# A change to a kernel

A Trainium2 kernel in raw Bass. Each change is traced through the code before it is run; then its result is given, and at the end why.

## The inputs

From the reference program:

~~~python
kernel_name = 'mk_conv_attn_hybrid_d4_conv_nhwc256_r4_23a715'
~~~

The reference program's inputs, by name, type and shape:

~~~text
x: float32 [4, 16, 16, 64]
L0_conv_wq: float32 [64, 8]
L0_conv_bq: float32 [8]
L0_conv_wk: float32 [64, 8]
L0_conv_bk: float32 [8]
L0_conv_wv: float32 [64, 64]
L0_conv_bv: float32 [64]
L0_conv_wo: float32 [64, 64]
L0_conv_bo: float32 [64]
L1_conv_wq: float32 [64, 64]
L1_conv_bq: float32 [64]
L1_conv_wk: float32 [64, 64]
L1_conv_bk: float32 [64]
L1_conv_wv: float32 [64, 64]
L1_conv_bv: float32 [64]
L1_conv_rpb: float32 [8, 13, 13]
L2_ffn_Wr: float32 [64, 8]
L2_ffn_br: float32 [8]
L2_ffn_W1: float32 [8, 64, 128]
L2_ffn_b1: float32 [8, 128]
L2_ffn_W2: float32 [8, 128, 64]
L2_ffn_b2: float32 [8, 64]
L2_ffn_gamma: float32 [64]
L2_ffn_beta: float32 [64]
L3_attn_att_w: float32 [192]
L3_attn_z_w: float32 [64, 128]
L3_attn_z_b: float32 [64]
L3_attn_r_w: float32 [64, 128]
L3_attn_r_b: float32 [64]
L3_attn_f_w: float32 [64, 128]
L3_attn_f_b: float32 [64]
L3_ffn_gate_w: float32 [64, 8]
L3_ffn_gate_b: float32 [8]
L3_ffn_w1: float32 [8, 64, 256]
L3_ffn_b1: float32 [8, 256]
L3_ffn_w2: float32 [8, 256, 64]
L3_ffn_b2: float32 [8, 64]
~~~

## The kernel

This version passes the check below. Parts that the changes do not touch are left out, as marked.

~~~python
from contextlib import ExitStack
import numpy as np
import concourse.bass as bass
from concourse import mybir
P = 128
B, HW, C = 4, 16, 64
N = HW * HW
TB = N // P
T = B * TB
C1 = C + 1
D0 = C // 8
# ... lines 12 to 22 stand in the diff
QUAD = 4
LAG = 3
PE_HEADS = (1, 4, 7)
E2, F2, TOPK = 8, 128, 2
CAP2 = float(-(-B * N * 5 // (4 * E2)))
E3, F3 = 8, 256
CAP3 = -(-B * N * 5 // (4 * E3))
SLOTS = E3 * CAP3
PAIRS = E3 // 2
TILES = SLOTS // P
GROUPS = ((0, 2), (2, 3), (3, 5))
# ... lines 34 to 42 left out
def columns(*pairs):
    at, where = 0, {}
    for name, width in pairs:
        where[name] = slice(at, at + width)
# ... lines 47 to 56 stand in the diff
        def sb(name, shape, dt=F32):
            return ctx.enter_context(nc.sbuf_tensor(name, shape, dt))
        sems = {}
        def sem(name):
            if name not in sems:
# ... lines 62 to 76 stand in the diff
            at = taken.get(id(mem), 0)
            size = int(np.prod(shape[1:]))
            taken[id(mem)] = at + size
            v = mem[0:shape[0], at:at + size]
            if len(shape) == 3:
                return v.rearrange("p (a b) -> p a b", a=shape[1])
            return v.rearrange("p (a b c) -> p a b c", a=shape[1], b=shape[2]) if len(shape) == 4 else v
        def view16(mem, *shape):
            at = taken.get(id(mem), 0)
            size = int(np.prod(shape[1:])) // 2
            taken[id(mem)] = at + size
            v = mem[0:shape[0], at:at + size].bitcast(BF16)
            if len(shape) == 3:
                return v.rearrange("p (a b) -> p a b", a=shape[1])
            return v.rearrange("p (a b c) -> p a b c", a=shape[1], b=shape[2]) if len(shape) == 4 else v
        biasQb = view16(half_mem, P, NH, TB * SPAN)
# ... lines 93 to 95 left out
        bias_rest = bias_mem[:, 0:pb].rearrange("p (h s) -> p h s", h=len(PE_HEADS))
        bias_part = bias_mem[:, pb:pb * 5 // 2].bitcast(BF16).rearrange("p (i h s) -> p i h s", i=3, h=len(PE_HEADS))
        mhalf = sb("mhalf", [P, T])
        ident = Cs[:, CST["ident"]]
# ... lines 100 to 109 left out
        X1 = sb("X1", [P, T, C])
        gn_st = sb("gn_st", [C, B, 6])
        gn_e = sb("gn_e", [C1, B, 2])
        gn_g = sb("gn_g", [C, 3 * B])
        gn_sq = sb("gn_sq", [C, B])
        gn_v = sb("gn_v", [C, B])
# ... lines 116 to 126 stand in the diff
        U1 = view(mid_mem, P, 3, TB * SPAN)
        P1 = view(mid_mem, P, 2 * QUAD, TB * SPAN)
        CT1 = view(mid_mem, P, 2, 512)
# ... lines 130 to 134 left out
        LN_STEPS = [("a", TB * b, TB) for b in range(B)] + \
# ... lines 136 to 143 left out
        XN = {s: sb("XN" + s, [P, T, C1]) for s in "abc"}
        XF = {s: sb("XF" + s, [C1, B * N]) for s in "ab"}
# ... lines 146 to 154 left out
        WAs = sb("WAs", [C1, WA_W])
        W2A = view(half_mem, P, E2, C)
        msum = sb("msum", [C, B])
        mean2 = sb("mean2", [C1, B])
# ... lines 159 to 162 left out
        loads1 = sb("loads1", [B, B])
        ones4 = sb("ones4", [B, P])
# ... lines 165 to 192 left out
        prefixb = sb("prefixb", [P, P], BF16)
# ... lines 194 to 207 left out
        twice = sb("twice", [P, C], F32R)
# ... lines 209 to 212 left out
        y3 = view(mid_mem, P, T, C)
        sat3 = view(mid_mem, P, T, C)
        top3 = view(mid_mem, P, T, C)
# ... lines 216 to 223 stand in the diff
                engine.wait_ge(sem("xn_act"), B // 2 * ON_ACT.index((s, half)) + b % (B // 2) + 1)
# ... lines 225 to 248 stand in the diff
                for k in range(2):
                    sp.dma_start(o_t[b + k], Y6[:, TB * (b + k):TB * (b + k) + TB, :]) \
                        .then_inc(sem("out_stored"), 16)
            sp.wait_ge(sem("out_stored"), 16 * B)
        @block.sync
        def _(sp):
            sp.dma_start(XT[:, :], xt).then_inc(sem("xt_landed"), 16)
# ... lines 256 to 270 stand in the diff
            sp.dma_start(W3s[:, :, :], w3).then_inc(sem("w3_landed"), 16)
            sp.dma_start(W2B[:, :, :, :], w2b).then_inc(sem("w2b_landed"), 16)
            final(sp)
        @block.gpsimd
        def _(pool):
            for k, (tile, value) in enumerate([
                    (VX[:, :, C:C1], 1.0), (XN1[C:C1, :], 1.0), (mhalf[:, :], -0.5),
                    (gn_e[C:C1, :, 0], 0.0), (gn_e[C:C1, :, 1], LN_EPS),
                    (V1[:, :, :, HD:VW], 0.0), (V1[:, :, :, HD:HD + 1], 1.0)]):
                if k:
                    pool.wait_ge(sem("pool_const"), k)
# ... lines 282 to 287 stand in the diff
                pool.wait_ge(sem("gn_v"), group + 1)
                pool.tensor_tensor(gn_r[:, columns], gn_v[:, columns], mhalf[0:C, columns], ALU.pow) \
                    .then_inc(sem("gn_rstd"), 1)
                pool.wait_ge(sem("gn_rstd"), group + 1)
                pool.tensor_tensor(gn_nb[:, columns], negated_mean, gn_r[:, columns], ALU.mult).then_inc(sem("gn_nb"), 1)
            group_scale(0, slice(0, 1), gn_g[:, 2:3])
            pool.wait_ge(sem("biasK_landed"), 16)
# ... lines 295 to 318 stand in the diff
                pool.wait_ge(sem("ln_ve"), n + 1)
                pool.tensor_tensor(ln_rs[s][:, t], ln_ve[s][:, t], mhalf[:, t], ALU.pow).then_inc(sem("ln_rs"), 1)
                if (s, half) in ON_ACT:
                    pool.wait_ge(sem("ln_rs"), n + 1)
                    pool.wait_ge(sem("ln_nm"), ON_ACT.index((s, half)) + 1)
                    pool.tensor_tensor(ln_nb[s][:, t], ln_nm[s][:, t], ln_rs[s][:, t], ALU.mult) \
                        .then_inc(sem("ln_nb"), 1)
            for b in range(B):
                for h in range(NH):
                    pool.wait_ge(sem("nm1"), b * NH + h + 1)
                    if b >= 2:
                        pool.wait_ge(sem("s1"), (b - 2) * NH + h + 1)
                    pool.tensor_tensor(
                        diag1[:, b % 2, h, :].rearrange("p (q k) -> p q k", q=TB),
# ... lines 333 to 338 stand in the diff
                rstd("a", b)
            pool.wait_ge(sem("x2_done"), B)
            pool.iota(iota_f[:, :], [[1, SLOTS]], base=1, channel_multiplier=0,
                      allow_small_or_imprecise_dtypes=True).then_inc(sem("later_const"), 1)
# ... lines 343 to 354 left out
            pool.tensor_tensor(SD[:, :, :], ident.unsqueeze(1).to_broadcast([P, T, P]),
                               sid[:, :].unsqueeze(2).to_broadcast([P, T, P]), ALU.mult).then_inc(sem("sd"), 1)
            for h in range(2):
# ... lines 358 to 362 left out
                pool.tensor_tensor(Y6[:, t, :], y3[:, t, :], X5[:, t, :], ALU.add).then_inc(sem("sum3"), 1)
        @block.tensor
        def _(pe):
            def keep_warm(n, idle):
                for _ in range(n):
                    pe.matmul(idle[:, :].rearrange("p (k q) -> p k q", k=4), onesb[:, :],
                              onesb[:, :].unsqueeze(1).to_broadcast([P, 4, P]), start=True, stop=True)
            pe.wait_ge(sem("onesb"), 1)
# ... lines 371 to 375 left out
            pe.wait_ge(sem("w0_landed"), 16)
# ... lines 377 to 395 left out
            pe.wait_ge(sem("scaled"), 1)
# ... lines 397 to 419 left out
            def attend0(b):
                pe.wait_ge(sem("pt0"), b + 1)
                if b == 0:
                    pe.wait_ge(sem("pool_const"), 1)
                    pe.wait_ge(sem("vx"), 1)
                if b < 2:
                    pe.wait_ge(sem("g0"), b + 3)
                else:
                    pe.wait_ge(sem("x1"), b - 1)
                for q in range(TB):
                    for k in range(TB):
                        last = pe.matmul(bank[2 + b % 2][:, q * C1:q * C1 + C1], S_PT[:, b, k, q * P:q * P + P],
                                         VX[:, TB * b + k, :], start=(k == 0), stop=(k == TB - 1))
                last.then_inc(sem("o0"), 1)
# ... lines 434 to 462 stand in the diff
            scores0(1)
            attend0(0)
            scores0(2)
            turn_x1(0)
            turn_p0(1)
            scores0(3)
            pair(0, 0, 1)
            turn_p0(2)
            attend0(1)
            attend0(2)
# ... lines 473 to 537 stand in the diff
                for k in range(TB):
                    for g in range(QUAD):
                        h = QUAD * half + g
# ... lines 541 to 545 left out
            def turn1(b):
# ... lines 547 to 549 left out
                for q in range(TB):
                    for g in range(2):
                        j = q * 2 + g
# ... lines 553 to 566 stand in the diff
                if m >= NH and m % NH == 2:
                    turn1(m // NH - 1)
# ... lines 569 to 573 left out
            def self_attention_c(lhs, hand_on, warm, middle):
                for i in range(B + 5):
                    keep_warm(warm.get(i, 0), bank[7])
                    if 0 <= i - 2 < B:
# ... lines 578 to 581 left out
                        scores(b, lhs, XF["c"]).then_inc(sem("att_s"), 1)
# ... lines 583 to 594 left out
                    if 0 <= i - 4 < B:
# ... lines 596 to 599 left out
                        attend(b, XN["c"], C1).then_inc(sem("att_ct_p"), 1)
                    if i >= 5:
                        hand_on(i - 5)
            def attend_a(b):
                pe.wait_ge(sem("a_exp"), b + 1)
                if b == 0:
                    pe.wait_ge(sem("later_const"), 1)
# ... lines 607 to 627 left out
                        pe.wait_ge(sem("later_const"), 3)
# ... lines 629 to 637 left out
            pe.wait_ge(sem("mean2"), 1)
            pe.wait_ge(sem("wa_landed"), 16)
# ... lines 640 to 688 left out
            def hand_on_c(b):
# ... lines 690 to 694 left out
                for q in range(TB):
                    c = slice(b * N + q * P, b * N + q * P + P)
                    dst = bank[b % 2][:, q * 3 * C:(q + 1) * 3 * C]
# ... lines 698 to 720 left out
            pe.wait_ge(sem("later_const"), 8)
# ... lines 722 to 738 left out
                    pe.wait_ge(sem("onesb"), 2)
# ... lines 740 to 744 left out
            def turn_y(group):
                first, end = GROUPS[group]
                if group == 0:
                    pe.wait_ge(sem("sb"), 2)
# ... lines 749 to 753 left out
            def scatter(group):
                first, end = GROUPS[group]
                pe.wait_ge(sem("yl"), group + 1)
# ... lines 757 to 764 left out
            for q in range(PAIRS + 1):
# ... lines 766 to 780 left out
                if q >= 1:
# ... lines 782 to 790 left out
                    for k in range(2):
                        for r in range(2):
                            last = pe.matmul(bank[f % 2][r * C:r * C + C, 0:CAP3], W2B[:, 2 * f + r, k, :],
                                             H3[:, (2 * f + r) % 4, k, :], start=(k == 0), stop=(k == 1),
                                             skip_group_check=True)
# ... lines 796 to 810 left out
        def _(act):
            act.dma_start(W8[:, :], w8).then_inc(sem("w8_landed"), 16)
            act.dma_start(W0s[:, :], w0).then_inc(sem("w0_landed"), 16)
# ... lines 814 to 822 stand in the diff
            def exp0(b):
                act.wait_ge(sem("nm0"), b + 1)
# ... lines 825 to 828 left out
            def turned_p0(b):
                act.wait_ge(sem("pt0_p"), b + 1)
                act.activation(S_PT[:, b, :, :].rearrange("p k q -> p (k q)"), bank[6 + b % 2][:, :], ACT.Copy) \
# ... lines 832 to 843 stand in the diff
                .then_inc(sem("vx"), 1)
            turned_p0(0)
            exp0(1)
            exp0(2)
            turned_p0(1)
# ... lines 849 to 870 stand in the diff
                    else:
                        act.wait_ge(sem("u1"), by_dve(n) + 1)
                        act.activation(P1[:, n % (2 * QUAD), :], U1[:, n % 3, :], ACT.Exp).then_inc(sem("p1"), 1)
                m = n - LAG - 1
                if m >= 0 and m % NH == NH - 1:
                    b = m // NH
                    act.wait_ge(sem("av1"), (b + 1) * NH // QUAD)
                    if b >= 2:
                        act.wait_ge(sem("turn1"), b - 1)
                    act.activation(CT1[:, b % 2, :], bank[4 + b % 2][:, :], ACT.Copy).then_inc(sem("ct1"), 1)
            def apply_act(s, src, half):
                act.wait_ge(sem("ln_nb"), ON_ACT.index((s, half)) + 1)
# ... lines 883 to 919 left out
            for i in range(B + 1):
# ... lines 921 to 924 left out
                if i >= 1:
                    b = i - 1
                    act.wait_ge(sem("a_s"), b + 1)
                    act.activation(S_PT[:, b, :, :].rearrange("p k q -> p (k q)"), bank[4 + b % 2][:, :], ACT.Exp,
                                   scale=float(C) ** -0.5).then_inc(sem("a_exp"), 1)
# ... lines 930 to 943 left out
            act.wait_ge(sem("pool_const"), 3)
# ... lines 945 to 974 left out
                act.activation(SB[:, h * 512:h * 512 + 512], bank[6 + h][:, :], ACT.Copy).then_inc(sem("sb"), 1)
# ... lines 976 to 978 left out
            def y_high(group):
                first, end = GROUPS[group]
# ... lines 981 to 984 left out
            for q in range(PAIRS + 1):
                for e in range(2 * q, min(2 * q + 2, E3)):
# ... lines 987 to 989 left out
                    act.activation(H3[:, e % 4, 0, :], UP3[0][e % 2][:, 0:CAP3], ACT.Relu,
                                   bias=Cs[:, CST["fb1"]][:, 2 * e:2 * e + 1]).then_inc(sem("h3"), 1)
                if q == PAIRS - 1:
                    y_high(0)
                if q >= 1:
                    f = q - 1
                    act.wait_ge(sem("down3"), f + 1)
                    act.activation(YT[:, f * CAP3:f * CAP3 + CAP3], bank[f % 2][:, 0:CAP3], ACT.Identity,
                                   bias=Cs[:, CST["fb2"]][:, f:f + 1]).then_inc(sem("yt"), 1)
# ... lines 999 to 1009 left out
            for h in range(2):
# ... lines 1011 to 1015 left out
                act.activation(wild3[:, t, :], y3[:, t, :], ACT.Abs, scale=0.0).then_inc(sem("wild3"), 1)
        @block.vector
        def _(dve):
            steps = [0]
            def counted(ins):
                steps[0] += 1
                ins.then_inc(sem("vector_step"), 1)
                return steps[0]
            def then(ins):
                dve.wait_ge(sem("vector_step"), counted(ins))
            dve.memset(onesb[:, :], 1.0).then_inc(sem("onesb"), 1)
            dve.wait_ge(sem("onesb"), 1)
            dve.tensor_copy(onesf[:, :], onesb[:, :]).then_inc(sem("onesb"), 1)
# ... lines 1029 to 1034 left out
            def update0(b):
                v = bank[2 + b % 2][:, 0:TB * C1].rearrange("p (q c) -> p q c", q=TB)
                dve.wait_ge(sem("o0"), b + 1)
                then(dve.reciprocal(rden[:, TB * b:TB * b + TB], v[:, :, C]))
                if b == 0:
                    dve.wait_ge(sem("x_landed"), 16)
                for q in range(TB):
                    t = TB * b + q
                    last = dve.scalar_tensor_tensor(
                        out=X1[:, t, :], in0=v[:, q, 0:C], scalar=rden[:, t:t + 1],
                        in1=X[:, t, :], op0=ALU.mult, op1=ALU.add)
# ... lines 1046 to 1069 stand in the diff
            maximum0(2)
            dve.wait_ge(sem("vector_step"), group_stats(0))
            then(dve.bn_aggr(gn_e[0:C, 0, :], gn_st[:, 0, :]))
            dve.scalar_tensor_tensor(out=gn_e[0:C, 0, 1:2], in0=gn_e[0:C, 0, 0:1], scalar=gn_e[0:C, 0, 0:1],
                                     in1=gn_e[0:C, 0, 1:2], op0=ALU.mult, op1=ALU.add).then_inc(sem("gn_e"), 1)
            group_variance(0, 0, 1)
# ... lines 1076 to 1097 stand in the diff
                                  bank[n % 2][:, 0:TB * SPAN].rearrange("p (q k) -> p q k", q=TB),
                                  AX.X, ALU.max, negate=True).then_inc(sem("nm1"), 1)
            def biased(n):
                dve.wait_ge(sem("s1"), n + 1)
# ... lines 1102 to 1111 left out
            def finish1_divide(b):
                v = bank[6][:, :].rearrange("p (j g w) -> p j g w", j=2 * TB, g=4)
                dve.wait_ge(sem("vector_step"), steps[0])
# ... lines 1115 to 1123 left out
            def blocks_of(s, k):
                n = LN_STEPS.index((s, k * T // 2, T // 2) if s != "a" else (s, TB * k, TB))
                first, blocks = LN_STEPS[n][1:]
                return range(first, first + blocks), n + 1
            def moments(s, src, ready, count, k):
                dve.wait_ge(sem(ready), count)
# ... lines 1130 to 1132 left out
            def aggregate(s, k):
                blocks, n = blocks_of(s, k)
                t = slice(blocks[0], blocks[-1] + 1)
                dve.wait_ge(sem("vector_step"), steps[0])
# ... lines 1137 to 1140 left out
                dve.tensor_scalar(ln_ve[s][:, t], ln_mv[s][:, t, 1], LN_EPS, None, ALU.add).then_inc(sem("ln_ve"), 1)
# ... lines 1142 to 1147 left out
            def apply(s, src, k):
                blocks, n = blocks_of(s, k)
                dve.wait_ge(sem("ln_mv"), n)
                dve.wait_ge(sem("ln_rs"), n)
                for t in blocks:
                    last = dve.tensor_scalar(XN[s][:, t, 0:C], src[:, t, :], ln_mv[s][:, t, 0:1], ln_rs[s][:, t:t + 1],
# ... lines 1154 to 1166 stand in the diff
                        finish1_reciprocal(b)
                    if step == 3:
                        finish1_divide(b)
# ... lines 1170 to 1181 left out
            def maxima_c(b):
                dve.wait_ge(sem("att_s"), b + 1)
                t = slice(TB * b, TB * b + TB)
                rows = bank[4 + b % 2][:, :].rearrange("p (q k) -> p q k", q=TB)
                dve.tensor_reduce(nmaxc[:, t], rows, AX.X, ALU.max, negate=True).then_inc(sem("att_nm"), 1)
# ... lines 1187 to 1208 left out
            dve.tensor_scalar(mean2[0:C, :], msum[:, :], 1.0 / N, None, ALU.mult).then_inc(sem("mean2"), 1)
# ... lines 1210 to 1213 left out
            dve.tensor_scalar(lg[:, 1, :], lg[:, 0, :], col[:, 2:3], None, ALU.mult).then_inc(sem("r_rw"), 1)
# ... lines 1215 to 1224 left out
            dve.tensor_scalar(col[:, 6:7], lg[:, 6, 0:1], -1.0, None, ALU.mult).then_inc(sem("r_nm"), 1)
# ... lines 1226 to 1318 left out
            rows = bank[4][:, 0:T * E3].rearrange("p (t e) -> p t e", t=T)
# ... lines 1320 to 1325 left out
            first = Cs[:, CST["first"]].rearrange("p (t e) -> p t e", t=T)
# ... lines 1327 to 1336 left out
            dve.tensor_copy(twice[:, :], Cs[:, CST["twice"]]).then_inc(sem("xl"), 1)
# ... lines 1338 to 1344 left out
            dve.wait_ge(sem("later_const"), 9)
# ... lines 1346 to 1357 left out
            dve.wait_ge(sem("sb"), 2)
# ... lines 1359 to 1364 left out
            def y_low(group):
                first, end = GROUPS[group]
                j = slice(2 * first, 2 * end)
                dve.wait_ge(sem("yh"), group + 1)
                dve.tensor_tensor(YHL[:, j, 1, :], TURN_Y[group][:, 0:(end - first) * P].rearrange("p (j c) -> p j c", c=C),
                                  YHL[:, j, 0, :].bitcast(F32), ALU.subtract).then_inc(sem("yl"), 1)
            for e in range(E3):
# ... lines 1372 to 1374 left out
                dve.tensor_scalar(H3[:, e % 4, 1, :], UP3[1][e % 2][:, 0:CAP3],
                                  Cs[:, CST["fb1"]][:, 2 * e + 1:2 * e + 2], 0.0, ALU.add, ALU.max).then_inc(sem("h3_v"), 1)
# ... lines 1377 to 1407 left out
def pack(pairs, where, rows, width):
    a = np.zeros((rows, width), np.float32)
    for name, value in pairs.items():
        a[:value.shape[0], where[name]] = value
# ... lines 1412 to 1420 stand in the diff
    start = np.array([window_start(i) for i in range(HW)])
    n = np.arange(N)
    i, j = n // HW, n % HW
# ... lines 1424 to 1432 left out
def kernel(**inputs):
# ... lines 1434 to 1437 left out
    pair = np.zeros((C1, C), np.float32)
    for c in range(C):
        pair[c, c // 2 * 2:c // 2 * 2 + 2] = 0.5
    pair[C] = 1.0
    tile, side = np.divmod(np.arange(TILES)[None], 2)
    s = p[:, None] + P * tile
    cst = pack({
# ... lines 1445 to 1448 left out
        "rev": np.tile(np.arange(E3, 0, -1, dtype=np.float32), (P, T)),
        "first": np.tile(np.arange(E3, dtype=np.float32) * CAP3, (P, T)),
        "expert": np.tile(np.arange(E3, dtype=np.float32), (P, T)),
# ... lines 1452 to 1457 stand in the diff
                         with_bias(a["L0_conv_wk"], a["L0_conv_bk"]).T], 1)
    wvT = np.zeros((C1, C1), np.float32)
    wvT[:C] = with_bias(a["L0_conv_wv"], a["L0_conv_bv"]).T
# ... lines 1461 to 1469 stand in the diff
    y3 = np.zeros((C1, C1), np.float32)
    y3[np.arange(C), np.arange(C)] = att[2 * C:]
    y3[C, :C] = att[C:2 * C]
# ... lines 1473 to 1475 left out
    wa = pack({
        "w1": np.concatenate([a["L2_ffn_W1"].transpose(1, 0, 2).reshape(C, E2 * F2),
                              a["L2_ffn_b1"].reshape(1, E2 * F2)]),
        "wr": with_bias(a["L2_ffn_Wr"], a["L2_ffn_br"]),
        "b2": a["L2_ffn_b2"].T,
        "y3": y3,
# ... lines 1482 to 1487 stand in the diff
        "w3": np.tile(a["L3_ffn_w1"].transpose(1, 0, 2), (2, 1, 1)),
        "w2a": a["L2_ffn_W2"].transpose(1, 0, 2),
        "w2b": a["L3_ffn_w2"].reshape(E3, 2, P, C).transpose(2, 0, 1, 3),
# ... lines 1491 to 1500 left out
~~~

## The check

Each version is built for the chip and then run in the instruction-level simulator with its race detector on. The run must end, and the outputs must be finite and agree with the reference within bounds. A version can fail by a data race, a semaphore race, a deadlock, NaN or inf, wrong values, a read of memory that it has not written, or a refusal by the build. The simulator fills memory that was never written with NaN and refuses most reads of bytes that still belong to an earlier tile. The race detector takes semaphore waits and drains, with what follows from them, as order. Queue order serves between TensorE's matmuls and transposes, except in the row-tile case below; on another engine it does not order a compute instruction's write after an earlier compute instruction's read, whatever the distance. It also counts as data races, when nothing orders them, two engines on one PSUM bank and 32-partition quadrant, reads included; two matmuls from different row tiles of one tiling mode into one bank and quadrant; and two Pool instructions in which different Q7 cores both read or both write the same 16 partitions, the cores being counted from each operand's start partition. A wait on an engine's compute instruction covers its earlier compute instructions. Most reads of SBUF or PSUM bytes last written under another tensor's name are refused, padding included.

## Change 1, to the kernel above

~~~diff
--- before.py
+++ after.py
@@ -12,11 +12,10 @@
 NH, HD, WIN = 8, 8, 7
 SPAN = (P // HW + WIN // 2) * HW
 OFF = (0, N - SPAN)
-NT = 9
-KS = NT * HD
+GROUP = 32
 VW = 32
 MASKED = -1e30
-WARM = {"update": 2, "group": 4, "scale": 6, "start": 9, "weights": 2, "stacks": 8, "b_norm": 12, "logits": 2, "loads": 4, "routing": 10,
+WARM = {"start": 9, "weights": 2, "b_norm": 12, "logits": 2, "loads": 4, "routing": 10,
         "selection": 11, "c_norm": 34, "c_steps": {1: 1, 2: 3, 3: 3}, "a_steps": {3: 4},
         "d_norm": 18, "d_norm_2": 2, "first_expert": 5, "slots": 9}
 AHEAD = 3
@@ -47,10 +46,10 @@
         at += width
     return where, at
 CST, CST_W = columns(("ident", P), ("prefix", P), ("pair", C), ("unpair", C), ("rev", T * E3),
-                     ("first", T * E3), ("slot", 10), ("expert", T * E3), ("fb1", E3 * 2), ("twice", C), ("fb2", PAIRS))
-W0, W0_W = columns(("wvT", C1), ("wo", C), ("wqk1", 2 * C), ("wv1", C))
+                     ("first", T * E3), ("slot", 10), ("expert", T * E3), ("fb1", E3 * 2), ("twice", C), ("fb2", PAIRS), ("half", 2))
+W0, W0_W = columns(("wvT", C1), ("wo", C))
 WA, WA_W = columns(("w1", E2 * F2), ("wr", E2), ("b2", E2), ("y3", C1), ("gx", 3 * C), ("ga", 3 * C),
-                   ("gate", E3))
+                   ("gate", E3), ("wq1", P), ("wk1", P), ("wv1", C))
 def hybrid_kernel(nc, x, xt, w8, w0, wa, w3, w2a, w2b, cst, bias_q, bias_k, lnw, out):
     ctx = ExitStack()
     with ctx:
@@ -62,15 +61,14 @@
                 sems[name] = ctx.enter_context(nc.semaphore(name))
             return sems[name]
         bank = [ctx.enter_context(nc.psum_tensor(f"bank{i}", [P, 512], F32)) for i in range(8)]
-        qk_parts = nc.dram_tensor("qk_parts", (B, 5, 2 * C, N), BF16, kind="Internal").ap()
         W8 = sb("W8", [D0, 2 * C1])
         W0s = sb("W0s", [C1, W0_W])
         Cs = sb("Cs", [P, CST_W])
         identb = sb("identb", [P, P], BF16)
         onesb = sb("onesb", [P, P], BF16)
         bias_mem = sb("bias_mem", [P, 2 * NH * TB * SPAN])
-        mid_mem = sb("mid_mem", [P, 7232 + (2 * QUAD - 3) * TB * SPAN])
-        half_mem = sb("half_mem", [P, 4992])
+        mid_mem = sb("mid_mem", [P, 6208 + (2 * QUAD - 3) * TB * SPAN])
+        half_mem = sb("half_mem", [P, 3456])
         stack_mem = sb("stack_mem", [P, B * NH * N])
         taken = {}
         def view(mem, *shape):
@@ -116,11 +114,8 @@
         gn_r = sb("gn_r", [C, B])
         gn_nb = sb("gn_nb", [C, B])
         XN1 = sb("XN1", [C1, B * N])
-        qkr = view(mid_mem, P, B * N)
-        part = view16(half_mem, P, 3, B * N)
-        words = B * NH * N // 2
-        QS, KSt = [stack_mem[0:KS, k * words:(k + 1) * words].bitcast(BF16)
-                   .rearrange("r (b h n) -> r b h n", b=B, h=NH) for k in range(2)]
+        Q1 = view(stack_mem, P, B, N)
+        K1 = view(stack_mem, P, B, 2, N)
         V1 = view(mid_mem, P, T, NH, VW)
         nm1 = sb("nm1", [P, B, NH, TB], BF16)
         diag1 = view16(half_mem, P, 2, NH, TB * P)
@@ -216,8 +211,10 @@
         wild3 = view(mid_mem, P, T, C)
         Y6 = view(mid_mem, P, T, C)
         table = sb("table", [1, 1])
+        def on_pe(n):
+            return n >= NH and n % NH in PE_HEADS
         def by_dve(n):
-            return n - sum(k % NH in PE_HEADS for k in range(n))
+            return n - sum(on_pe(k) for k in range(n))
         def normed(engine, s, b):
             half = b // (B // 2)
             if (s, half) in ON_ACT:
@@ -225,24 +222,11 @@
             else:
                 others = sum((s, h) in ON_ACT for h in range(half))
                 engine.wait_ge(sem(s + "_xn"), b + 1 - B // 2 * others)
-        QK_BANK = (4, 6, 5, 4)
+        X1T_BANK = (0, 5, 6, 7)
         UP3 = ((bank[3], bank[4]), (bank[5], bank[2]))
         TURN_Y = (bank[6], bank[3], bank[4])
         block = ctx.enter_context(nc.Block())
         o_t = out.rearrange("b (q p) c -> b p q c", p=P)
-        def store_parts(queue, b, parts, at):
-            queue.wait_ge(sem("qk_part"), 2 * b + parts - 1)
-            queue.dma_start(qk_parts[b, at:at + parts].rearrange("i r n -> r i n"), part[:, 0:parts, b * N:b * N + N]) \
-                .then_inc(sem(f"parts_stored{b}"), 16)
-        def load_stack(queue, b, pieces):
-            queue.wait_ge(sem(f"parts_stored{b}"), 2 * 16)
-            for kind, piece in pieces:
-                side, stack = (0, QS) if kind == "queries" else (1, KSt)
-                first = 0 if kind == "queries" else piece
-                stack = stack[3 * HD * piece:3 * HD * piece + 3 * HD]
-                rows = qk_parts[b, first:first + 3].rearrange("i (d s h) n -> s (i d) (h n)", d=HD, s=2)[side]
-                queue.dma_start(stack[:, b, :, :].rearrange("r h n -> r (h n)"), rows) \
-                    .then_inc(sem(f"stack_landed{b}"), 16)
         def final(sp):
             for b in range(0, B, 2):
                 sp.wait_ge(sem("y6"), b + 2)
@@ -256,15 +240,8 @@
             sp.dma_start(Cs[:, :], cst).then_inc(sem("cst_landed"), 16)
             sp.dma_start(X[:, :, :], x.rearrange("b (q p) c -> p (b q) c", p=P)).then_inc(sem("x_landed"), 16)
             sp.dma_start(biasQ[:, :, :], bias_q).then_inc(sem("biasQ_landed"), 16)
+            sp.dma_start(WAs[:, :], wa).then_inc(sem("wa_landed"), 16)
             sp.dma_start(biasK[:, :, :], bias_k).then_inc(sem("biasK_landed"), 16)
-            sp.dma_start(WAs[:, :], wa).then_inc(sem("wa_landed"), 16)
-            store_parts(sp, 0, 2, 3)
-            store_parts(sp, 0, 3, 0)
-            load_stack(sp, 0, [("keys", 1), ("queries", 0), ("queries", 1)])
-            for b in range(1, B):
-                store_parts(sp, b, 2, 3)
-                store_parts(sp, b, 3, 0)
-                load_stack(sp, b, [(kind, piece) for piece in range(3) for kind in ("queries", "keys")])
             sp.wait_ge(sem("x2_done"), B)
             sp.dma_start(W2A[:, :, :], w2a).then_inc(sem("w2a_landed"), 16)
             sp.dma_start(gb[:, :, :], lnw.unsqueeze(0).to_broadcast([P, 2, C])).then_inc(sem("gb_landed"), 16)
@@ -282,6 +259,14 @@
                 pool.memset(tile, value).then_inc(sem("pool_const"), 1)
             pool.wait_ge(sem("cst_landed"), 16)
             pool.tensor_copy(identb[:, :], ident).then_inc(sem("pool_const"), 1)
+            for k, (tile, value) in enumerate([
+                    (XN["a"][:, :, C:C1], 1.0), (XN["c"][:, :, C:C1], 1.0), (XF["a"][C:C1, :], 1.0),
+                    (XF["b"][C:C1, :], 1.0),
+                    (mean2[C:C1, :], 1.0), (ones4[:, :], 1.0), (loads1[:, :], float(N))]):
+                if k:
+                    pool.wait_ge(sem("later_const"), k)
+                pool.memset(tile, value).then_inc(sem("later_const"), 1)
+            pool.tensor_copy(prefixb[:, :], Cs[:, CST["prefix"]]).then_inc(sem("later_const"), 1)
             pool.wait_ge(sem("biasQ_landed"), 16)
             pool.tensor_copy(biasQb[:, :, :], biasQ[:, :, :]).then_inc(sem("pool_const"), 1)
             def group_scale(group, columns, negated_mean):
@@ -295,24 +280,9 @@
             pool.wait_ge(sem("pool_const"), 9)
             some_heads = slice(PE_HEADS[0], NH, PE_HEADS[1] - PE_HEADS[0])
             pool.tensor_copy(bias_part[:, 0, :, :], biasK[:, some_heads, :]).then_inc(sem("bias_part"), 1)
-            pool.wait_ge(sem("qk_part"), 2)
             pool.wait_ge(sem("bias_part"), 1)
             pool.tensor_tensor(bias_rest[:, :, :], biasK[:, some_heads, :], bias_part[:, 0, :, :], ALU.subtract) \
                 .then_inc(sem("bias_part"), 1)
-            group_scale(1, slice(1, B), gn_g[:, 2 * B + 1:3 * B])
-            pool.wait_ge(sem("bias_part"), 2)
-            pool.tensor_copy(bias_part[:, 1, :, :], bias_rest[:, :, :]).then_inc(sem("bias_part"), 1)
-            pool.wait_ge(sem("bias_part"), 3)
-            pool.tensor_tensor(bias_part[:, 2, :, :], bias_rest[:, :, :], bias_part[:, 1, :, :], ALU.subtract) \
-                .then_inc(sem("bias_part"), 1)
-            for k, (tile, value) in enumerate([
-                    (XN["a"][:, :, C:C1], 1.0), (XN["c"][:, :, C:C1], 1.0), (XF["a"][C:C1, :], 1.0),
-                    (XF["b"][C:C1, :], 1.0),
-                    (mean2[C:C1, :], 1.0), (ones4[:, :], 1.0), (loads1[:, :], float(N))]):
-                if k:
-                    pool.wait_ge(sem("later_const"), k)
-                pool.memset(tile, value).then_inc(sem("later_const"), 1)
-            pool.tensor_copy(prefixb[:, :], Cs[:, CST["prefix"]]).then_inc(sem("later_const"), 1)
             def rstd(s, half=0):
                 n = LN_STEPS.index((s, half * T // 2, T // 2) if s != "a" else (s, TB * half, TB))
                 t = slice(LN_STEPS[n][1], LN_STEPS[n][1] + LN_STEPS[n][2])
@@ -333,6 +303,15 @@
                         identb[:, :].unsqueeze(1).to_broadcast([P, TB, P]),
                         nm1[:, b, h, :].unsqueeze(2).to_broadcast([P, TB, P]), ALU.mult) \
                         .then_inc(sem("diag1"), 1)
+                    if b == 0 and h == 3:
+                        group_scale(1, slice(1, B), gn_g[:, 2 * B + 1:3 * B])
+                    if b == 0 and h == 5:
+                        pool.wait_ge(sem("bias_part"), 2)
+                        pool.tensor_copy(bias_part[:, 1, :, :], bias_rest[:, :, :]).then_inc(sem("bias_part"), 1)
+                    if b == 0 and h == 7:
+                        pool.wait_ge(sem("bias_part"), 3)
+                        pool.tensor_tensor(bias_part[:, 2, :, :], bias_rest[:, :, :], bias_part[:, 1, :, :],
+                                           ALU.subtract).then_inc(sem("bias_part"), 1)
                     if h == 6 and b >= 2:
                         rstd("a", b - 2)
             for b in range(2, B):
@@ -434,29 +413,33 @@
             def turn_x1(b):
                 pe.wait_ge(sem("x1"), b + 1)
                 for q in range(TB):
-                    last = pe.transpose(bank[b][0:C, q * P:q * P + P], X1[:, TB * b + q, :], ident)
+                    last = pe.transpose(bank[X1T_BANK[b]][0:C, q * P:q * P + P], X1[:, TB * b + q, :], ident)
                 last.then_inc(sem("x1t_p"), 1)
             def pair(group, first, count):
                 pe.wait_ge(sem("gn_e"), group + 1)
                 if group == 0:
                     pe.wait_ge(sem("pool_const"), 5)
                 at = N + 3 * first
-                pe.matmul(bank[0][0:C, at:at + 2 * count], Cs[0:C1, CST["pair"]],
+                dst = bank[X1T_BANK[group * (B - 1)]]
+                pe.matmul(dst[0:C, at:at + 2 * count], Cs[0:C1, CST["pair"]],
                           gn_e[:, first:first + count, :].rearrange("c b k -> c (b k)"), start=True, stop=True)
-                pe.matmul(bank[0][0:C, at + 2 * count:at + 3 * count], Cs[0:C, CST["unpair"]],
+                pe.matmul(dst[0:C, at + 2 * count:at + 3 * count], Cs[0:C, CST["unpair"]],
                           gn_e[0:C, first:first + count, 0], start=True, stop=True).then_inc(sem("gn_pair"), 1)
             def project(b):
-                if b == 2:
-                    pe.wait_ge(sem("xn1_v"), 1)
-                else:
-                    pe.wait_ge(sem("xn1"), min(b, 2) + 1)
+                pe.wait_ge(sem("xn1"), b + 1)
                 if b == 0:
                     pe.wait_ge(sem("pool_const"), 7)
-                    pe.wait_ge(sem("scaled"), 2)
-                if b == 3:
-                    pe.wait_ge(sem("qk_rest"), 1)
-                pe.matmul(bank[QK_BANK[b]][:, 0:N], W0s[:, W0["wqk1"]], XN1[:, b * N:b * N + N],
-                          start=True, stop=True).then_inc(sem("qk_p"), 1)
+                    pe.wait_ge(sem("wa_landed"), 16)
+                k_bank, q_bank, at = (6, 4, 0) if b == 0 else (X1T_BANK[b], X1T_BANK[b], N)
+                pe.matmul(bank[k_bank][:, 0:N], WAs[:, WA["wk1"]], XN1[:, b * N:b * N + N],
+                          start=True, stop=True).then_inc(sem("k1_p"), 1)
+                pe.matmul(bank[q_bank][:, at:at + N], WAs[:, WA["wq1"]], XN1[:, b * N:b * N + N],
+                          start=True, stop=True).then_inc(sem("q1_p"), 1)
+            def values1(first, end, to):
+                for t in range(first, end):
+                    last = pe.matmul(to[:, t * C:t * C + C], XN1[:, t * P:t * P + P], WAs[:, WA["wv1"]],
+                                     start=True, stop=True)
+                last.then_inc(sem("v1_p"), 1)
             scores0(0)
             values0()
             turn_p0(0)
@@ -473,65 +456,85 @@
             project(0)
             turn_p0(3)
             turn_x1(1)
-            turn_x1(2)
-            attend0(3)
-            keep_warm(WARM["update"], bank[7])
-            turn_x1(3)
-            keep_warm(WARM["group"], bank[7])
-            pair(1, 1, 3)
-            keep_warm(WARM["scale"], bank[7])
-            project(1)
-            project(2)
-            project(3)
-            for t in range(T):
-                last = pe.matmul(bank[7][:, t * C:t * C + C], XN1[:, t * P:t * P + P], W0s[:, W0["wv1"]],
-                                 start=True, stop=True)
-            last.then_inc(sem("v1_p"), 1)
-            def max_scores(b, h):
+            values1(0, TB, bank[2])
+            def head_rows(h):
+                return slice(GROUP * (h % QUAD), GROUP * (h % QUAD) + GROUP)
+            def max_bias(b, h):
                 n = b * NH + h
                 if n == 0:
-                    keep_warm(WARM["stacks"], bank[0])
-                if h == 0:
-                    pe.wait_ge(sem(f"stack_landed{b}"), 6 * 16)
-                    if b == 0:
-                        pe.wait_ge(sem("pool_const"), 9)
+                    pe.wait_ge(sem("pool_const"), 9)
                 if n >= 2:
                     pe.wait_ge(sem("nm1"), n - 1)
                 for q in range(TB):
-                    dst = bank[n % 2][:, q * SPAN:q * SPAN + SPAN]
-                    pe.matmul(dst, QS[:, b, h, q * P:q * P + P], KSt[:, b, h, OFF[q]:OFF[q] + SPAN],
-                              start=True, stop=False)
-                    last = pe.matmul(dst, identb[:, :], biasQb[:, h, q * SPAN:q * SPAN + SPAN],
-                                     start=False, stop=True)
-                last.then_inc(sem("mx1"), 1)
-            def exact_scores(b, h):
+                    pe.matmul(bank[n % 2][:, q * SPAN:q * SPAN + SPAN], identb[:, :],
+                              biasQb[:, h, q * SPAN:q * SPAN + SPAN], start=(q == 0), stop=False, skip_group_check=True)
+            def keys_ready(b, h):
+                if h == 0 and b == 0:
+                    pe.wait_ge(sem("q1"), 1)
+                if h % QUAD == 0:
+                    pe.wait_ge(sem("k1"), 2 * b + h // QUAD + 1)
+                    if b >= 1:
+                        pe.wait_ge(sem("q1"), b + 1)
+            def max_product(b, h, q):
+                n = b * NH + h
+                r = head_rows(h)
+                return pe.matmul(bank[n % 2][:, q * SPAN:q * SPAN + SPAN], Q1[r, b, q * P:q * P + P],
+                                 K1[r, b, h // QUAD, OFF[q]:OFF[q] + SPAN], start=False, stop=(q == TB - 1),
+                                 skip_group_check=True)
+            def exact_biases(b, h):
                 n = b * NH + h
                 pe.wait_ge(sem("diag1"), n + 1)
+                if n == 0:
+                    pe.wait_ge(sem("v1"), 1)
                 if n >= 2:
-                    if (n - 2) % NH in PE_HEADS:
+                    if on_pe(n - 2):
                         pe.wait_ge(sem("p1"), n - 1)
                     else:
                         pe.wait_ge(sem("u1"), by_dve(n - 2) + 1)
-                if n == PE_HEADS[0]:
+                if n == 1:
+                    pe.wait_ge(sem("x1"), B)
+                if n == NH + PE_HEADS[0]:
                     pe.wait_ge(sem("bias_part"), 4)
                 for k in range(TB):
                     span = slice(k * SPAN, k * SPAN + SPAN)
                     dst = bank[2 + n % 2][:, span]
-                    pe.matmul(dst, KSt[:, b, h, k * P:k * P + P], QS[:, b, h, OFF[k]:OFF[k] + SPAN],
-                              start=True, stop=False)
-                    if h in PE_HEADS:
+                    pe.matmul(dst, onesb[:, :], diag1[:, b % 2, h, OFF[k]:OFF[k] + SPAN],
+                              start=(k == 0), stop=False, skip_group_check=True)
+                    if on_pe(n):
                         for i in range(3):
                             pe.matmul(dst, identb[:, :], bias_part[:, i, PE_HEADS.index(h), span],
-                                      start=False, stop=False)
-                    last = pe.matmul(dst, onesb[:, :], diag1[:, b % 2, h, OFF[k]:OFF[k] + SPAN],
-                                     start=False, stop=True)
-                last.then_inc(sem("s1"), 1)
+                                      start=False, stop=False, skip_group_check=True)
+            def exact_product(b, h, k):
+                n = b * NH + h
+                r = head_rows(h)
+                return pe.matmul(bank[2 + n % 2][:, k * SPAN:k * SPAN + SPAN], K1[r, b, h // QUAD, k * P:k * P + P],
+                                 Q1[r, b, OFF[k]:OFF[k] + SPAN], start=False, stop=(k == TB - 1),
+                                 skip_group_check=True)
+            def max_scores(b, h):
+                max_bias(b, h)
+                keys_ready(b, h)
+                for q in range(TB):
+                    last = max_product(b, h, q)
+                last.then_inc(sem("mx1"), 1)
+            def both_scores(n):
+                here = divmod(n, NH)
+                ahead = divmod(n + AHEAD, NH)
+                if n + AHEAD < B * NH:
+                    max_bias(*ahead)
+                    keys_ready(*ahead)
+                exact_biases(*here)
+                for i in range(TB):
+                    if n + AHEAD < B * NH:
+                        mx = max_product(*ahead, i)
+                    ex = exact_product(*here, i)
+                if n + AHEAD < B * NH:
+                    mx.then_inc(sem("mx1"), 1)
+                ex.then_inc(sem("s1"), 1)
             def attend1(quad):
                 b, half = divmod(quad, NH // QUAD)
                 pe.wait_ge(sem("p1"), QUAD * (quad + 1))
-                if quad == 0:
-                    pe.wait_ge(sem("v1"), 1)
-                    pe.wait_ge(sem("qk_rest"), B)
+                if b == 1 and half == 0:
+                    pe.wait_ge(sem("v1"), 2)
                 if half == 0 and b >= 2:
                     pe.wait_ge(sem("ct1"), b - 1)
                 c0 = half * N
@@ -553,14 +556,26 @@
                         last = pe.transpose(bank[6][:, j * P:j * P + P],
                                             CT1[:, b % 2, g * N + q * P:g * N + q * P + P], ident)
                 last.then_inc(sem("turn1"), 1)
-            for n in range(AHEAD):
-                max_scores(n // NH, n % NH)
+            max_scores(0, 0)
+            attend0(3)
+            turn_x1(2)
+            max_scores(0, 1)
+            turn_x1(3)
+            max_scores(0, 2)
             for n in range(B * NH + LAG):
-                b, h = divmod(n, NH)
-                if b < B:
-                    if n + AHEAD < B * NH:
-                        max_scores((n + AHEAD) // NH, (n + AHEAD) % NH)
-                    exact_scores(b, h)
+                if n < B * NH:
+                    both_scores(n)
+                if n == 0:
+                    pair(1, 1, 3)
+                if n == 3:
+                    project(1)
+                if n == 6:
+                    project(2)
+                if n == 8:
+                    project(3)
+                if n == 10:
+                    pe.wait_ge(sem("k1"), 2 * B)
+                    values1(TB, T, bank[7])
                 m = n - LAG
                 if m >= 0 and m % QUAD == QUAD - 1:
                     attend1(m // QUAD)
@@ -814,9 +829,6 @@
             act.wait_ge(sem("a0"), 1)
             act.activation(A0[:, :], bank[6][0:C1, 0:C1], ACT.Copy, scale=float(D0) ** -0.5) \
                 .then_inc(sem("scaled"), 1)
-            act.wait_ge(sem("w0_landed"), 16)
-            wq = W0s[:, W0["wqk1"]].rearrange("c (d s h) -> c d s h", d=HD, s=2)[:, :, 0, :]
-            act.activation(wq, wq, ACT.Copy, scale=float(HD) ** -0.5).then_inc(sem("scaled"), 1)
             for b in range(B):
                 act.wait_ge(sem("g0_p"), b + 1)
                 act.activation(G0[:, b * N:b * N + N], bank[b][0:C1, 0:N], ACT.Copy).then_inc(sem("g0"), 1)
@@ -832,12 +844,22 @@
                     .then_inc(sem("pt0"), 1)
             def normed0(b):
                 act.wait_ge(sem("gn_nb"), min(b, 1) + 1)
-                act.activation(XN1[0:C, b * N:b * N + N], bank[b][0:C, 0:N], ACT.Identity,
+                act.activation(XN1[0:C, b * N:b * N + N], bank[X1T_BANK[b]][0:C, 0:N], ACT.Identity,
                                bias=gn_nb[:, b:b + 1], scale=gn_r[:, b:b + 1]).then_inc(sem("xn1"), 1)
-            def high_part(b):
-                act.wait_ge(sem("qk_p"), b + 1)
-                act.activation(part[:, 0, b * N:b * N + N], bank[QK_BANK[b]][:, 0:N], ACT.Copy) \
-                    .then_inc(sem("part_high"), 1)
+            def keys1(b):
+                act.wait_ge(sem("k1_p" if b == 0 else "q1_p"), b + 1)
+                for s in range(2):
+                    act.activation(K1[:, b, s, :], bank[6 if b == 0 else X1T_BANK[b]][:, 0:N], ACT.Copy,
+                                   scale=Cs[:, CST["half"]][:, s:s + 1]).then_inc(sem("k1"), 1)
+            def queries1(b):
+                act.wait_ge(sem("q1_p"), b + 1)
+                act.activation(Q1[:, b, :], bank[X1T_BANK[b]][:, N:2 * N], ACT.Copy, scale=float(HD) ** -0.5) \
+                    .then_inc(sem("q1"), 1)
+            def values1(first, end, of):
+                act.wait_ge(sem("v1_p"), 1 + (first > 0))
+                act.activation(V1[:, first:end, :, 0:HD],
+                               of[:, first * C:end * C].rearrange("p (t h d) -> p t h d", t=end - first, h=NH),
+                               ACT.Copy).then_inc(sem("v1"), 1)
             exp0(0)
             act.wait_ge(sem("vx_p"), 1)
             act.activation(VX[:, :, 0:C], bank[7][:, :].rearrange("p (t c) -> p t c", t=T), ACT.Copy) \
@@ -849,22 +871,31 @@
             turned_p0(2)
             normed0(0)
             exp0(3)
-            high_part(0)
+            keys1(0)
             turned_p0(3)
-            load_stack(act, 0, [("keys", 0), ("keys", 2), ("queries", 2)])
-            normed0(1)
-            normed0(3)
-            for b in range(1, B):
-                high_part(b)
-            act.wait_ge(sem("v1_p"), 1)
-            act.activation(V1[:, :, :, 0:HD],
-                           bank[7][:, :].rearrange("p (t h d) -> p t h d", t=T, h=NH), ACT.Copy).then_inc(sem("v1"), 1)
+            values1(0, TB, bank[2])
             for n in range(B * NH + LAG + 2):
                 b, h = divmod(n, NH)
                 if b < B:
                     if n >= 2 * QUAD and n % QUAD == 0:
                         act.wait_ge(sem("av1"), n // QUAD - 1)
-                    if h in PE_HEADS:
+                    if n == 2:
+                        normed0(1)
+                    if n == 4:
+                        queries1(1)
+                        keys1(1)
+                        normed0(2)
+                    if n == 6:
+                        normed0(3)
+                    if n == 8:
+                        queries1(2)
+                        keys1(2)
+                    if n == 10:
+                        queries1(3)
+                        keys1(3)
+                    if n == 12:
+                        values1(TB, T, bank[7])
+                    if on_pe(n):
                         act.wait_ge(sem("s1"), n + 1)
                         act.activation(P1[:, n % (2 * QUAD), :], bank[2 + n % 2][:, 0:TB * SPAN], ACT.Exp) \
                             .then_inc(sem("p1"), 1)
@@ -1046,24 +1077,19 @@
                 last.then_inc(sem("x1"), 1)
             def group_stats(b):
                 dve.wait_ge(sem("x1t_p"), b + 1)
-                return counted(dve.bn_stats(gn_st[:, b, :], bank[b][0:C, 0:N]))
+                return counted(dve.bn_stats(gn_st[:, b, :], bank[X1T_BANK[b]][0:C, 0:N]))
             def group_variance(group, first, count):
                 t = slice(first, first + count)
                 at = 3 * first
                 dve.wait_ge(sem("gn_pair"), group + 1)
-                then(dve.tensor_copy(gn_g[:, at:at + 3 * count], bank[0][0:C, N + at:N + at + 3 * count]))
+                then(dve.tensor_copy(gn_g[:, at:at + 3 * count], bank[X1T_BANK[group * (B - 1)]][0:C, N + at:N + at + 3 * count]))
                 means = gn_g[:, at:at + 2 * count].rearrange("c (b k) -> c b k", k=2)
                 then(dve.tensor_tensor(gn_sq[:, t], means[:, :, 0], gn_g[:, at + 2 * count:at + 3 * count], ALU.mult))
                 dve.tensor_tensor(gn_v[:, t], means[:, :, 1], gn_sq[:, t], ALU.add).then_inc(sem("gn_v"), 1)
-            def lower_parts(b):
-                c = slice(b * N, b * N + N)
-                dve.wait_ge(sem("part_high"), b + 1)
-                dve.tensor_tensor(qkr[:, c], bank[QK_BANK[b]][:, 0:N], part[:, 0, c], ALU.subtract) \
-                    .then_inc(sem("qk_rest"), 1)
-                dve.wait_ge(sem("qk_rest"), b + 1)
-                dve.tensor_copy(part[:, 1, c], qkr[:, c]).then_inc(sem("qk_part"), 1)
-                dve.wait_ge(sem("qk_part"), 2 * b + 1)
-                dve.tensor_tensor(part[:, 2, c], qkr[:, c], part[:, 1, c], ALU.subtract).then_inc(sem("qk_part"), 1)
+            def queries1(b):
+                dve.wait_ge(sem("q1_p"), b + 1)
+                dve.tensor_scalar(Q1[:, b, :], bank[4][:, 0:N], float(HD) ** -0.5, None, ALU.mult) \
+                    .then_inc(sem("q1"), 1)
             maximum0(0)
             maximum0(1)
             update0(0)
@@ -1076,22 +1102,8 @@
             maximum0(3)
             update0(1)
             update0(2)
+            queries1(0)
             group_stats(1)
-            lower_parts(0)
-            group_stats(2)
-            update0(3)
-            dve.wait_ge(sem("vector_step"), group_stats(3))
-            for b in range(1, B):
-                last = dve.bn_aggr(gn_e[0:C, b, :], gn_st[:, b, :])
-            then(last)
-            then(dve.tensor_tensor(gn_sq[:, 1:B], gn_e[0:C, 1:B, 0], gn_e[0:C, 1:B, 0], ALU.mult))
-            dve.tensor_tensor(gn_e[0:C, 1:B, 1], gn_e[0:C, 1:B, 1], gn_sq[:, 1:B], ALU.add).then_inc(sem("gn_e"), 1)
-            group_variance(1, 1, B - 1)
-            dve.wait_ge(sem("gn_nb"), 2)
-            dve.tensor_scalar(XN1[0:C, 2 * N:3 * N], bank[2][0:C, 0:N], gn_r[:, 2:3], gn_nb[:, 2:3],
-                              ALU.mult, ALU.add).then_inc(sem("xn1_v"), 1)
-            for b in range(1, B):
-                lower_parts(b)
             def maxima(n):
                 dve.wait_ge(sem("mx1"), n + 1)
                 dve.tensor_reduce(nm1[:, n // NH, n % NH, :],
@@ -1154,13 +1166,24 @@
                                              ALU.subtract, ALU.mult)
                     if t % TB == TB - 1:
                         last.then_inc(sem(s + "_xn"), 1)
-            for n in range(AHEAD):
-                maxima(n)
+            maxima(0)
+            update0(3)
+            group_stats(2)
+            maxima(1)
+            dve.wait_ge(sem("vector_step"), group_stats(3))
+            for b in range(1, B):
+                last = dve.bn_aggr(gn_e[0:C, b, :], gn_st[:, b, :])
+            then(last)
+            then(dve.tensor_tensor(gn_sq[:, 1:B], gn_e[0:C, 1:B, 0], gn_e[0:C, 1:B, 0], ALU.mult))
+            dve.tensor_tensor(gn_e[0:C, 1:B, 1], gn_e[0:C, 1:B, 1], gn_sq[:, 1:B], ALU.add).then_inc(sem("gn_e"), 1)
+            maxima(2)
             for n in range(B * NH + 5):
                 if n + AHEAD < B * NH:
                     maxima(n + AHEAD)
-                if n < B * NH and n % NH not in PE_HEADS:
+                if n < B * NH and not on_pe(n):
                     biased(n)
+                if n == 0:
+                    group_variance(1, 1, B - 1)
                 b, step = (n - 4) // NH - 1, (n - 4) % NH
                 if b >= 0:
                     if step == 2:
@@ -1412,9 +1435,10 @@
     return a
 def with_bias(w, b):
     return np.concatenate([w, b[None, :]], 0)
-def feature_side_head(wq, wk):
-    both = [w.reshape(-1, NH, HD).swapaxes(1, 2) for w in (wq, wk)]
-    return np.stack(both, 2).reshape(-1, 2 * NH * HD)
+def by_row_group(w):
+    groups = np.zeros((w.shape[0], QUAD, GROUP // HD, HD), np.float32)
+    groups[:, :, 0:NH // QUAD, :] = w.reshape(-1, NH // QUAD, QUAD, HD).swapaxes(1, 2)
+    return groups.reshape(-1, P)
 def bias_tables(rpb):
     q = np.full((P, NH, TB, SPAN), MASKED, np.float32)
     k = np.full((P, NH, TB, SPAN), MASKED, np.float32)
@@ -1452,6 +1476,7 @@
         "fb1": a["L3_ffn_b1"].reshape(E3, 2, P).transpose(2, 0, 1).reshape(P, E3 * 2),
         "twice": np.tile(np.eye(C, dtype=np.float32), (2, 1)),
         "fb2": a["L3_ffn_b2"].reshape(PAIRS, 2 * C).T,
+        "half": (p[:, None] % GROUP // HD == np.arange(2)[None]).astype(np.float32),
         "slot": ((s // CAP3 * 2 + side) * CAP3 + s % CAP3 + 1).astype(np.float32),
     }, CST, P, CST_W)
     w8 = np.concatenate([with_bias(a["L0_conv_wq"], a["L0_conv_bq"]).T,
@@ -1461,9 +1486,6 @@
     wvT[C, C] = 1.0
     w0 = pack({
         "wvT": wvT, "wo": with_bias(a["L0_conv_wo"], a["L0_conv_bo"]),
-        "wqk1": feature_side_head(with_bias(a["L1_conv_wq"].T, a["L1_conv_bq"]),
-                                  with_bias(a["L1_conv_wk"].T, a["L1_conv_bk"])),
-        "wv1": with_bias(a["L1_conv_wv"].T, a["L1_conv_bv"]),
     }, W0, C1, W0_W)
     bias_q, bias_k = bias_tables(a["L1_conv_rpb"])
     att = a["L3_attn_att_w"]
@@ -1482,6 +1504,9 @@
         "gx": with_bias(gw[:, :C].T, gbias),
         "ga": gw[:, C:].T,
         "gate": with_bias(a["L3_ffn_gate_w"], a["L3_ffn_gate_b"]),
+        "wq1": by_row_group(with_bias(a["L1_conv_wq"].T, a["L1_conv_bq"])),
+        "wk1": by_row_group(with_bias(a["L1_conv_wk"].T, a["L1_conv_bk"])),
+        "wv1": with_bias(a["L1_conv_wv"].T, a["L1_conv_bv"]),
     }, WA, C1, WA_W)
     arrays = {
         "x": a["x"].reshape(B, N, C), "xt": with_bias(a["x"].reshape(B * N, C).T, np.ones(B * N, np.float32)), "w8": w8, "w0": w0, "wa": wa,
~~~

### Trace

1. The diff, hunk by hunk.
- Constants: `GROUP = 32` replaces `NT`, `KS`; four `WARM` keys go.
- Columns: `cst` gains `half` (2); `wqk1`, `wv1` leave `W0`; `WA` gains `wq1`, `wk1`, `wv1`.
- Memory: `qk_parts` goes; `mid_mem` and `half_mem` shrink; `Q1` [128,4,256] and `K1` [128,4,2,256] become fp32 views of `stack_mem`.
- Helpers: `on_pe` excludes batch 0; `X1T_BANK = (0, 5, 6, 7)`; `store_parts`, `load_stack` go.
- SP: `WAs` loads earlier; the stack DMAs go.
- Pool: the `later_const` memsets move up; the `qk_part` wait goes; `group_scale(1)` and two `bias_part` steps move into the `diag1` loop.
- PE: `turn_x1`, `pair`, `project` change banks; `values1` is new; `turn_x1(2)`, `attend0(3)`, `turn_x1(3)` move later; scores become bias plus 32-row products; new semaphores `k1_p`, `q1_p`, `k1`, `q1`.
- ACT: `keys1`, `queries1`, `values1` replace `high_part`.
- DVE: `queries1(0)` replaces `lower_parts`; `update0(3)` and the group statistics move.
- Host: `by_row_group`, `half`.

2. Sizes. T = 8, TB = 2, SPAN = 176. `qkr` took 1024 words, and 7232 − 1024 = 6208. `part` took 3·1024/2 = 1536 words, and 4992 − 1536 = 3456. `Q1` and `K1` take 3072 of the 8192 words of `stack_mem`. Net SBUF use falls.

3. Layout and operands. `by_row_group` puts head h = 4s + g at columns 32g + 8s to 32g + 8s + 7 and zeros elsewhere. `half[:, s]` is 1 where `p % 32 // 8 == s`, so `K1[r, b, h // QUAD]` keeps head h alone and the product with `Q1[r]` contracts over its 8 features. `head_rows` starts at 0, 32, 64, 96, the row positions that the Trainium skill, "TensorE: Matmul & The Clock Gate", names as legal when both operands start there; both use the same `r`. The `scale` of `keys1` is a [128,1] fp32 SBUF operand.

4. Accumulation. `max_bias` sets `start` at q = 0 only. That clears the bank's written-bits, so q = 1 overwrites columns 176 to 351 and the products add. `exact_biases` has the same form with k, its three bias parts adding after the `onesb` matmul. The sums are right.

5. Row tiles. In `both_scores(n)` the two products go to `bank[(n+3) % 2]` and `bank[2 + n % 2]`, never one bank. Reuse two steps later, from another row group, stands behind `nm1 >= n − 1` for the maxima and behind `u1` or `p1` for the exact scores; each follows the engine that read the earlier product.

6. `project(0)` writes bank 6 and bank 4. ACT runs `turned_p0(2)` (bank 6) and `exp0(2)` before `normed0(0)`, so `xn1 >= 1` covers both. `wa_landed` covers the weights. `turn_x1(1)` now writes bank 5: `x1 >= 2` covers `maximum0(3)`. The bodies of `scores0` and `turn_p0` are left out, so the order against `exp0(3)` cannot be read.

7. `values1(0, TB, bank[2])` writes `to[:, t * C:t * C + C]` for t = 0, 1: bank 2, columns 0 to 127, all 128 partitions. Who else uses bank 2 at that point? `attend0(2)` wrote `bank[2 + b % 2][:, q * C1:q * C1 + C1]`, columns 0 to 129. DVE reads them in `update0(2)` through `v = bank[2 + b % 2][:, 0:TB * C1]`: a reciprocal of columns 64 and 129, then two `scalar_tensor_tensor`. The last of these raises `x1` to 3.

8. Is `values1` ordered after `x1 = 3`? The PE function holds no wait. The PE sequence is `attend0(2)`, `project(0)`, `turn_p0(3)`, `turn_x1(1)`, `values1`.
- `attend0(2)`: `x1 >= 1`.
- `project(0)`: `xn1 >= 1`, through `gn_nb` 1 and `gn_v` 1, back to `group_variance(0, 0, 1)`, which DVE issues before `maximum0(3)`.
- `turn_p0(3)`: body left out; ACT's `exp0(3)` waits `nm0 >= 4`, which reaches only the maximum that precedes `update0(1)`.
- `turn_x1(1)`: `x1 >= 2`, the end of `update0(1)`.

The only printed wait for `x1 >= 3` at this place was in `turn_x1(2)`, and the diff moves it behind `max_scores(0, 0)` and `attend0(3)`. The event `x1 = 2` releases PE only; DVE begins `update0(2)` after `update0(1)` in its own program order, once `o0 >= 3`, and PE, two transposes later, writes the same columns. A TensorE write and a VectorE read of the same bytes are unordered. The Trainium skill, "PSUM — Partial Sum Buffer", states that such a pair on one bank and quadrant raises a collision error and gives the reader wrong data.

9. ACT's `values1(0, TB, bank[2])` waits only `v1_p >= 1`, so its read of bank 2 is also unordered with `update0(2)`: two readers on one bank, which the check counts as well.

10. Later bank reuse. `turn_x1(2)` writes bank 6 while `keys_ready` has waited only `k1 >= 1`; `attend0(3)` waits `pt0 >= 4`, and `turned_p0(3)` follows both `keys1(0)` copies, which closes it and also frees bank 7 for `turn_x1(3)`. Bank 0 is freed by `xn1 >= 1`, bank 1 by `g0 >= 4` in `attend0(1)`. `exact_biases` at n = 0 waits `v1 >= 1` and follows `turn_x1(2)`; at n = 1 it waits `x1 >= 4` for bank 3. `pair(1)` in bank 7 follows `gn_e >= 2`; `normed0(3)` follows `gn_nb >= 2`. At n = 10, `k1 >= 8` covers bank 7 for `values1(TB, T, ...)` and bank 6 for `turn1(0)` at n = 13, since `queries1` precedes `keys1`.

11. Semaphore `q1` has two writers. DVE gives 1; ACT's first increment waits `q1_p >= 2`, from `project(1)`, which PE issues after `q1 >= 1`. The count is unambiguous.

12. Cycles. `project(1)` at n = 3 needs `normed0(1)`, hence `gn_nb` 2. Pool gives it at h = 3 after `nm1` 4 and `gn_v` 2, which need only PE's n = 0 work. PE at n = 5 wants `k1 >= 3`, `q1 >= 2`; ACT supplies them at n = 4. PE at n = 9 wants `bias_part >= 4`, given at h = 7. PE at n = 10 wants `k1 >= 8`; ACT at n = 10 needs `s1` 10 and `q1_p` 4, both issued. ACT at n = 12 needs `av1` 2 and `v1_p` 2, both from n = 10. `attend1(2)` at n = 14 then finds `v1` 2. No chain returns to itself.

13. Removed waits. `qk_part >= 2` guarded no operand of the Pool subtraction; `pool_const >= 9` and `bias_part >= 1` remain. `v1 >= 1` moved from `attend1(0)` to `exact_biases`, which is earlier on PE. `scaled >= 2` went with the scaling it awaited.

14. Weighing. The printed lines show no ground for a build refusal, no deadlock and no layout error. The unordered write of steps 7 and 8 is missing its wait on every schedule, and it occurs before any of the new score code runs. The ACT read of step 9 comes next, and corrupted `X1` blocks 4 and 5 would show only at the end. The forecast is a data race on bank 2 between PE's `values1(0, TB, bank[2])` and DVE's `update0(2)`.

Verdict before the run: it fails with a data race (chance of passing: 4 in 100).

### Result

The version failed with a data race.

~~~text
PsumBankConflict: PSUM bank conflict (core 0): PE WRITE(bank2) and the earlier DVE READ(bank2) both use PSUM bank 2, partitions 0-31, and nothing orders them: the earlier instruction is DVE instruction #22 and engine PE is only synchronized with DVE instructions through #19.
Prior Instruction I-1907 : DVE TensorScalarPtr out=[dt.float32@X1_set+320:[[512, 128], [1, 64]]] in=[dt.float32@bank2_set+65:[[512, 128], [1, 64]], dt.float32@rden_set+5:[[8, 128], [1, 1]], dt.float32@X_set+320:[[512, 128], [1, 64]]] op0=AluOpType.mult reverse0=False op1=AluOpType.add reverse1=False apply_transpose=False is_tensor_scalar_addr=False is_scalar_tensor_tensor=True is_tensor_tensor_scan=False negate_second_output=False  update:S[x1]++1
Current Instruction I-352 :  PE Matmult out=[dt.float32@bank2_set:[[512, 128], [1, 64]]] in=[dt.float32@WAs_set+1753:[[1817, 65], [1, 64]], dt.float32@XN1_set:[[1024, 65], [1, 128]]] start_tensor_calc=True stop_tensor_calc=True tile_size=(128, 128) tile_position=(0, 0) 
~~~

## Trying a fix

Steps 7 and 8 found this fault: PE's Matmult is `values1(0, TB, bank[2])`, and DVE #22, reading `bank2_set+65`, belongs to `update0(2)`. PE is ordered only through DVE #19. It needs `x1 >= 3` before the write, which also orders the ACT read of step 9.

~~~diff
--- before.py
+++ after.py
@@ -457,4 +457,5 @@
             turn_p0(3)
             turn_x1(1)
+            pe.wait_ge(sem("x1"), 3)
             values1(0, TB, bank[2])
             def head_rows(h):
~~~

`x1` reaches 3 with the last read of `update0(2)`, so PE's write follows it, and `v1_p` carries the order to ACT. `update0(2)` needs only `attend0(2)`, already issued, so no cycle arises. The remaining risk is a fault hidden behind this one: the 32-row products over full-height bias matmuls, or a reuse of shrunken memory in lines left out. Other printed bank reuses trace as ordered, which favours a pass. Chance of passing: 80 in 100.

The patched version passed the check.

The run confirms that the wait for `x1 >= 3` suffices for the check; the patched version was not run on a chip. It cures the fault and gives up the overlap of `values1(0, TB, bank[2])` with `update0(2)`. Placing that call after `turn_x1(2)`, which already waits for 3, looks equally ordered but is untried. "Other printed bank reuses trace as ordered" goes too far: the reads by `exp0`, and the banks they use, are left out.

## Why change 1 failed

The rule that decides the case is in the message: two engines use one PSUM bank and quadrant, and nothing orders them; the Trainium skill, "PSUM — Partial Sum Buffer", adds that two engines there at once collide, even at different addresses. Before the change the next write to bank 2 was `turn_x1(2)`, behind its own wait for `x1 >= 3`. A chip would be harmed too: that page reports a collision error and wrong reads when such accesses overlap (not run).

The trace in hindsight. Steps 7 and 8 decided it, and they hold.

The message settles the doubt in step 8 about the left-out body of `turn_p0(3)`: it brought PE no later order on DVE. Step 6 took the bank read by `exp0(2)` from left-out lines and left the order against `exp0(3)` open; the patched version, unchanged there, shows that the checker raises nothing. Step 13's "guarded no operand" rested on left-out `bias_mem` views. The ACT read of step 9 was unordered as stated, and the same wait closes it.

To carry over. When a change puts a new matmul into a PSUM bank, or moves the instruction that carried a wait, find the last access, read or write, that each other engine makes to the same bank and quadrant. Confirm that the matmul is ordered after that access, by a wait or through a chain of waits; here the wait must reach 3 and not 2.
